# A change to a kernel

A Trainium2 kernel in raw Bass. Each change is traced through the code before it is run; then its result is given, and at the end why.

## The inputs

The reference program's inputs, by name, type and shape:

~~~text
x: float32 [4, 256, 256]
ctx_2048: float32 [4, 256, 256]
mask_Bx1xS2_ff0: float32 [4, 1, 256]
mask_BxSxS2_ff0: float32 [4, 256, 256]
L0_attn_Wq: float32 [256, 3072]
L0_attn_Wkv_a: float32 [256, 128]
L0_attn_kv_norm_w: float32 [64]
L0_attn_Wkv_b: float32 [64, 4096]
L0_attn_Wo: float32 [2048, 256]
L0_ffn_W: float32 [256, 256]
L0_ffn_gate_w: float32 [8, 256]
L0_ffn_A: float32 [8, 16, 256]
L0_ffn_B: float32 [8, 256, 16]
L1_attn_Wq: float32 [256, 2048]
L1_attn_Wk: float32 [256, 128]
L1_attn_Wv: float32 [256, 128]
L1_attn_Wo: float32 [2048, 256]
L1_xattn_Wq: float32 [256, 256]
L1_xattn_bq: float32 [256]
L1_xattn_Wkv: float32 [256, 512]
L1_xattn_bkv: float32 [512]
L1_xattn_Wp: float32 [256, 256]
L1_xattn_bp: float32 [256]
L1_ffn_lut: float32 [16]
L1_ffn_gate_idx: int32 [688, 256]
L1_ffn_up_idx: int32 [688, 256]
L1_ffn_down_idx: int32 [256, 688]
L2_attn_pre_norm_w: float32 [256]
L2_attn_w_a: float32 [256, 256]
L2_attn_w_i: float32 [256, 256]
L2_attn_w_v: float32 [256, 256]
L2_attn_out_proj_w: float32 [256, 256]
L2_attn_decay_bias: float32 [256]
L2_attn_ffn_norm_w: float32 [256]
L2_attn_w_gate_up: float32 [256, 2048]
L2_attn_w_down: float32 [1024, 256]
L2_xattn_w: float32 [256]
L2_xattn_u: float32 [256]
L2_ffn_gate_w: float32 [1024, 256]
L2_ffn_gate_b: float32 [1024]
L2_ffn_val_w: float32 [1024, 256]
L2_ffn_val_b: float32 [1024]
L2_ffn_out_w: float32 [256, 1024]
L2_ffn_out_b: float32 [256]
L3_attn_w_qkv: float32 [256, 768]
L3_attn_b_qkv: float32 [768]
L3_attn_w_out: float32 [256, 256]
L3_attn_b_out: float32 [256]
L3_xattn_wq: float32 [256, 256]
L3_xattn_bq: float32 [256]
L3_xattn_wk: float32 [256, 256]
L3_xattn_bk: float32 [256]
L3_xattn_wv: float32 [256, 256]
L3_xattn_bv: float32 [256]
L3_xattn_wo: float32 [256, 256]
L3_xattn_bo: float32 [256]
L3_ffn_W1: float32 [7, 256, 256]
L3_ffn_Wg: float32 [7, 256, 256]
L3_ffn_W2: float32 [7, 256, 256]
L3_ffn_Ws1: float32 [256, 256]
L3_ffn_Wsg: float32 [256, 256]
L3_ffn_Ws2: float32 [256, 256]
L3_ffn_gate_w: float32 [256, 7]
L3_ffn_gate_b: float32 [7]
L3_ffn_biases: float32 [7]
~~~

## The kernel

This version passes the check below. Parts that the changes do not touch are left out, as marked.

~~~python
import math
import numpy as np
import concourse.bass as bass
from concourse import mybir
from concourse.alu_op_type import AluOpType as ALU
ACT = mybir.ActivationFunctionType
AX = mybir.AxisListType
F32 = mybir.dt.float32
BF16 = mybir.dt.bfloat16
F16 = mybir.dt.float16
I16 = mybir.dt.int16
U8 = mybir.dt.uint8
I32 = mybir.dt.int32
U32 = mybir.dt.uint32
P = 128
NB, S, D = 4, 256, 256
TB = S // P
NT = NB * TB
CB = TB * D
KH = D // P
H = 16
# ... lines 22 to 30 left out
INTER = 688
LUT = 16
NJ1 = -(-INTER // P)
LUTC = 536
CHUNK = 64
FFN2 = 1024
HID2 = 1024
NE3, TOP3 = 7, 3
HG, GROUPS = 4, H // 4
UNITS = GROUPS * NB * 2
MEET = "meet"
class Signal:
    def __init__(self, nc, name, step=1):
        self.sem, self.step, self.n, self.at = nc.alloc_semaphore(name), step, 0, {}
    def up(self, *key):
        self.n += self.step
        if key:
            self.at[key] = self.n
        return self.sem, self.step
    def all(self, *key):
        self.at[key] = self.n
    def now(self):
        return self.sem, self.n
# ... lines 54 to 65 left out
        if asked and all(x is MEET for x in asked.values()):
# ... lines 67 to 77 left out
def products(t, out, pairs, start=True, stop=True):
    n = len(pairs)
    for i, (lhs_t, rhs) in enumerate(pairs):
        ins = t.matmul(out, lhs_t, rhs, start=start and i == 0, stop=stop and i == n - 1)
    return ins
def turns(t, ident, moves):
    for out, src in moves:
        ins = t.transpose(out, src, ident[0:src.shape[0], 0:src.shape[0]])
    return ins
class Cut:
    def __init__(self, region, at=0):
        self.region, self.at = region, at
    def take(self, cols, dt=F32):
# ... lines 91 to 95 left out
class Bank:
    def __init__(self, t):
        self.f = t[:, :]
        self.h = t[:, :].bitcast(BF16)
def build(nc, d, out):
    t, v, a, g, sp = nc.tensor, nc.vector, nc.scalar, nc.gpsimd, nc.sync
# ... lines 102 to 107 left out
    banks = [Bank(x[:, c * 512:(c + 1) * 512]) for x in pair for c in range(2)] + [Bank(x) for x in rest_]
    wide = [x[:, :] for x in pair]
    def sb(name, cols, dt=F32):
# ... lines 111 to 115 left out
    id_f = sb("identity", P)
# ... lines 117 to 120 left out
    xt = sb("normed_t", KH * NB * S)
# ... lines 122 to 125 left out
    big_b = sb("big_b", 4096)
    arena_a = sb("arena_a", 12544)
    arena_b = sb("arena_b", 10240)
    work = sb("work", 6272)
    lut_w = sb("lut_weights", 2 * KH * INTER + NJ1 * D)
    lut_v = sb("lut_values", LUT)
    def x_of(b):
        return x[:, b * CB:(b + 1) * CB]
    x8 = x.rearrange("p (t c) -> p t c", t=NT)
    def rows8(r):
        return r.rearrange("p (o c) -> p o c", o=1).broadcast_to([P, NT, r.shape[-1]])
    W = {}
# ... lines 138 to 186 left out
    stored = signal("store", 16)
    def load(n):
        up = loaded[n].up if n in loaded else None
# ... lines 190 to 253 left out
    ts, vs, as_, gs = signal("tensor_steps"), signal("vector_steps"), signal("scalar_steps"), signal("gpsimd_steps")
    normed_v, normed_a = signal("normed_by_vector"), signal("normed_by_scalar")
    turned, xt_v, xt_a = signal("normed_turned"), signal("normed_t_by_vector"), signal("normed_t_by_scalar")
    added = signal("residual_added")
    def xt_of(s, b):
        return (xt_a if b % 2 else xt_v, s, b)
    def lhs(x_t, i, k):
        return x_t[:, k * NB * S + i * P:k * NB * S + (i + 1) * P]
    def rsqrt(dst, src, tmp):
        v.wait_ge(*vs.now())
        v.tensor_scalar(dst.bitcast(I32), src.bitcast(I32), -0.5, float(0x5F3759DF), ALU.mult, ALU.add).then_inc(*vs.up())
        for _ in range(3):
            v.wait_ge(*vs.now())
            v.scalar_tensor_tensor(tmp, dst, -0.5, dst, ALU.mult, ALU.mult).then_inc(*vs.up())
# ... lines 268 to 270 left out
            v.scalar_tensor_tensor(dst, tmp, 1.5, dst, ALU.add, ALU.mult).then_inc(*vs.up())
# ... lines 272 to 278 left out
    def copied_t(b, src, half=False):
        return (xt.rearrange("p (k c) -> p k c", k=KH)[:, :, b * S:(b + 1) * S],
                src[:, 0:KH * S].rearrange("p (k c) -> p k c", k=KH))
    def norm_vector(s, nf, bank_of=None):
        norm_scale(s)
        for b in range(NB):
            i = 2 * b
            v.tensor_scalar(nf[:, i * D:(i + 1) * D], x[:, i * D:(i + 1) * D], mv[:, 2 * i:2 * i + 1], rs[:, i:i + 1],
                            ALU.subtract, ALU.mult).then_inc(*normed_v.up(s, b))
            if bank_of and b % 2 == 0:
                v.wait_ge(*(yield turned, s, b))
                v.tensor_copy(*copied_t(b, banks[bank_of(b)].f)).then_inc(*xt_v.up(s, b))
    def norm_scalar(s, nf, bank_of=None):
        nm = tiny[:, 0:8]
        a.wait_ge(*(yield vs, s, "scale"))
        for b in range(NB):
            i = 2 * b + 1
            a.activation(nf[:, i * D:(i + 1) * D], x[:, i * D:(i + 1) * D], ACT.Identity,
                         scale=rs[:, i:i + 1], bias=nm[:, i:i + 1]).then_inc(*normed_a.up(s, b))
            if bank_of and b % 2:
                a.wait_ge(*(yield turned, s, b))
                a.copy(*copied_t(b, banks[bank_of(b)].f)).then_inc(*xt_a.up(s, b))
# ... lines 301 to 308 stand in the diff
                t.wait_ge(*(yield xt_of(s, b - 2)))
            token_turns(banks[bank_of(b)].f, nf[:, b * CB:(b + 1) * CB], id_f).then_inc(*turned.up(s, b))
    def low(b):
        return b % 2
    def high(b):
# ... lines 314 to 319 left out
    def finish(s, b, y):
        v.tensor_tensor(x_of(b), y, x_of(b), ALU.add).then_inc(*added.up(s, b))
        v.wait_ge(*added.now())
        statistics(b)
    def meetings(n):
        for _ in range(n):
# ... lines 326 to 330 left out
    def lut_load(c):
        sp.dma_start(lut_i[c % 2], d["lut_idx"][:, c * LUTC:(c + 1) * LUTC]).then_inc(*chunk_in[c % 2].up(c))
# ... lines 333 to 357 left out
    def some(steps, n):
        for _ in range(n):
            answer = None
            while True:
                try:
                    asks = steps.send(answer)
                except StopIteration:
                    return
                if asks is None:
                    break
                answer = yield asks
# ... lines 369 to 376 left out
    class Attention:
        def __init__(self, s, dt, dv, scale, causal, outs=None, q_cols=0, depth=2, turned_in=None):
            w, st = Cut(work), Cut(small)
            self.s, self.dv, self.scale, self.causal = s, dv, scale, causal
            self.qt = [w.take(q_cols, dt) for _ in range(2)] if q_cols else None
            self.depth = depth
            self.eb = [w.take(512) for _ in range(2 * depth)]
            self.pt = [(turned_in or w).take(512) for _ in range(4)]
            self.oc = [w.take(TB * HG * dv) for _ in range(2)] if outs is None else outs
            self.mx, self.ls, self.rl = ([st.take(4) for _ in range(2)] for _ in range(3))
            self.kw = [P * (i + 1) if causal else S for i in range(TB)]
            self.ko = [0, self.kw[0]]
            self.blocks = [(i, j) for j in range(TB) for i in range(TB) if j * P < self.kw[i]]
            self.turn_no, self.bank01, self.emptied = 0, {}, []
# ... lines 391 to 399 left out
        _, b, p, m = unit(n)
# ... lines 401 to 410 left out
        _, b, p, m = unit(n)
# ... lines 412 to 501 left out
        for out_, lhs_t, rhs, first, last in moves:
# ... lines 503 to 526 left out
    def l0_attention():
# ... lines 528 to 536 left out
        nf = big_a[:, 0:NB * CB]
# ... lines 538 to 549 left out
        def tensor():
# ... lines 551 to 586 left out
            for n in range(UNITS + 8):
                if 0 <= n - 6 < UNITS:
                    yield from heads_tensor(A, n - 6, head_moves(n - 6))
                if n < UNITS and n % 2 == 0:
                    gg, b, _, m = unit(n)
                    for i in range(TB):
                        bank, empty = A.next_bank(("q", m, i), (vs, s, "rope2", m, i))
# ... lines 594 to 597 left out
                if 0 <= n - 2 < UNITS:
                    u = n - 2
                    _, b, p, m = unit(u)
                    bank, empty = A.next_bank(("qt", u), (q_t_v if u % 2 else q_t_a, s, u))
# ... lines 602 to 626 left out
        def vector():
# ... lines 628 to 649 left out
            back = lut_vector(chunks)
            for n in range(UNITS + 8):
# ... lines 652 to 656 left out
                if n < UNITS and n % 2 == 0:
                    _, b, _, m = unit(n)
                    q = qb[b % 2].rearrange("p (t h c) -> p t h c", t=TB, h=HG)
                    for i in range(TB):
                        v.wait_ge(*(yield q_lora, s, m, i))
                        bank = A.bank01["q", m, i]
# ... lines 663 to 723 left out
        def gpsimd():
# ... lines 725 to 737 left out
            back = lut_gpsimd(chunks)
# ... lines 739 to 774 left out
        v.tensor_reduce(largest, src, AX.X, ALU.max, apply_absolute_value=True).then_inc(*vs.up(s, "largest"))
# ... lines 776 to 806 left out
    def l0_cross():
        s = "l0x"
        nf = big_a[:, 0:NB * CB]
# ... lines 810 to 849 left out
        def scalar():
            yield from norm_scalar(s, nf)
            yield from cross_values_scalar(s)
            for b in range(NB):
                a.wait_ge(*(yield turned, s, b))
                a.copy(xqt.rearrange("p (k c) -> p k c", k=KH)[:, :, b * S:(b + 1) * S],
                       banks[b].h[:, 0:KH * S].rearrange("p (k c) -> p k c", k=KH)).then_inc(*xt_a.up(s, b))
# ... lines 857 to 864 left out
    class Gates:
        def __init__(self, c, lg, n, k, biases=None):
            self.lg, self.n, self.k, self.biases = lg, n, k, biases
            self.p, self.r, self.m8, self.i8, self.wm, self.eq = (c.take(NT * 8) for _ in range(6))
            self.iu = c.take(NT * 8, U32)
            self.mx, self.sm = c.take(NT), c.take(NT)
    def by_token(q):
        return q.rearrange("p (t c) -> p t c", c=8)
    def to_each(q, n):
        return bcast(q.rearrange("p (t o) -> p t o", o=1), n)
    def gates_vector(G_, s):
        n, t3 = G_.n, by_token
        p, sm, wm = G_.p, G_.sm, G_.wm
        v.wait_ge(*vs.now())
        if n < 8:
            v.memset(p, 0.0)
            v.memset(G_.r, -1e30)
# ... lines 882 to 887 stand in the diff
        v.reciprocal(sm, sm).then_inc(*vs.up())
        v.wait_ge(*vs.now())
        v.tensor_tensor(t3(p)[:, :, 0:n], t3(p)[:, :, 0:n], to_each(sm, n), ALU.mult).then_inc(*vs.up())
        v.wait_ge(*vs.now())
        r = p
        if G_.biases is not None:
# ... lines 894 to 899 stand in the diff
        for i in range(NT):
# ... lines 901 to 906 stand in the diff
            v.tensor_tensor(t3(G_.eq if j else wm), i3, t3(G_.i8)[:, :, j:j + 1].broadcast_to([P, NT, 8]), ALU.is_equal).then_inc(*vs.up())
            if j:
                v.wait_ge(*vs.now())
                v.tensor_tensor(wm, wm, G_.eq, ALU.add).then_inc(*vs.up())
        v.wait_ge(*vs.now())
        v.tensor_tensor(wm, wm, p, ALU.mult).then_inc(*vs.up())
        v.wait_ge(*vs.now())
        v.tensor_reduce(sm, t3(wm), AX.X, ALU.add).then_inc(*vs.up())
        v.wait_ge(*vs.now())
        v.reciprocal(sm, sm).then_inc(*vs.up())
        v.wait_ge(*vs.now())
        v.tensor_tensor(t3(wm), t3(wm), to_each(sm, 8), ALU.mult).then_inc(*vs.up())
        v.wait_ge(*vs.now())
    def gates_scalar(G_, s):
        a.wait_ge(*(yield vs, s, "logits"))
        p3 = by_token(G_.p)[:, :, 0:G_.n]
        a.activation(p3, p3, ACT.Exp).then_inc(*as_.up(s, "exp"))
    def l0_ffn():
# ... lines 925 to 929 left out
        G_ = Gates(w, lg, E0, 2)
        nf = big_a[:, 0:NB * CB]
        hb = [banks[2 + b].f[:, 0:TB * GW].rearrange("p (t c) -> p t c", t=TB) for b in range(NB)]
        def tensor():
# ... lines 934 to 936 left out
            for b in range(NB):
                t.wait_ge(*(yield xt_of(s, b)))
                for i in range(TB):
                    ins = products(t, hb[b][:, i, :], [(lhs(xt, b * TB + i, k), W["ag2"][:, k * GW:(k + 1) * GW]) for k in range(KH)])
                ins.then_inc(*ts.up(s, "low", b))
            for b in range(1, NB):
                yield from cross_keys_tensor(s, b)
            for b in range(NB + 1):
                if b < NB:
# ... lines 946 to 948 left out
                    else:
                        t.wait_ge(*(yield xt_of(s, b + 2)))
                    turns(t, id_f, [(banks[b % 2].f[:, i * P:(i + 1) * P], hw[b % 2][:, i * P:(i + 1) * P])
                                    for i in range(TB)]).then_inc(*ts.up(s, "turned", b))
                if b:
                    c = b - 1
                    t.wait_ge(*(yield as_, s, "hwt", c))
                    if c >= 2:
                        t.wait_ge(*(yield added, s, c - 2))
                    else:
                        t.wait_ge(*(yield as_, s, "k", c + 2))
                    for i in range(TB):
                        ins = products(t, banks[6 + c % 2].f[:, i * D:(i + 1) * D],
                                       [(lhs(xt, c * TB + i, k), W["w2"][:, k * D:(k + 1) * D]) for k in range(KH)] +
# ... lines 963 to 965 left out
        def vector():
            yield from norm_vector(s, nf, low)
# ... lines 968 to 974 stand in the diff
                if b < NB:
                    if b >= 2:
                        v.wait_ge(*(yield ts, s, "turned", b - 2))
                    for i in range(TB):
                        ins = v.tensor_tensor(hw[b % 2][:, i * P:(i + 1) * P].rearrange("p (e r) -> p e r", e=E0),
                                              hb[b][:, i, 0:P].rearrange("p (e r) -> p e r", e=E0),
                                              bcast(G_.wm[:, (b * TB + i) * 8:(b * TB + i + 1) * 8].rearrange("p (e o) -> p e o", o=1), R0), ALU.mult)
# ... lines 982 to 986 left out
        def scalar():
# ... lines 988 to 992 left out
            for b in range(NB):
                a.wait_ge(*(yield ts, s, "turned", b))
                if b >= 2:
                    a.wait_ge(*(yield ts, s, "out", b - 2))
                a.copy(hwt[b % 2], banks[b % 2].f[:, 0:TB * P]).then_inc(*as_.up(s, "hwt", b))
# ... lines 998 to 1004 left out
    def l1_attention():
# ... lines 1006 to 1008 left out
        nf, c2 = big_a[:, 0:NB * CB], Cut(big_a, NB * CB)
# ... lines 1010 to 1019 left out
        def tensor():
# ... lines 1021 to 1034 left out
            for n in range(UNITS + 6):
                if 0 <= n - 4 < UNITS:
                    yield from heads_tensor(A, n - 4, head_moves(n - 4))
                if n < UNITS and n % 2 == 0:
                    gg, b, _, m = unit(n)
                    for hp in range(HG // 2):
                        bank, empty = A.next_bank(("q", m, hp), (q_lora, s, m, hp))
# ... lines 1042 to 1066 left out
        def vector():
# ... lines 1068 to 1072 left out
            back = lut_vector(chunks)
# ... lines 1074 to 1107 left out
        def gpsimd():
            yield MEET
            back = lut_gpsimd(chunks)
# ... lines 1111 to 1125 left out
    def l1_cross():
# ... lines 1127 to 1136 left out
        nf = ca.take(NB * CB)
# ... lines 1138 to 1161 left out
        def value_keys(c, z):
            first = c + z // 2 * 256 + z % 2
# ... lines 1164 to 1166 left out
        def at(n):
# ... lines 1168 to 1218 left out
        def vector():
# ... lines 1220 to 1263 left out
            for n in range(N + 14):
# ... lines 1265 to 1278 left out
                if (i := ended_at(n - 13)) is not None:
                    v.wait_ge(*(yield gs, s, "bias", i))
                    v.wait_ge(*(yield out_made, s, i))
                    x_i = x[:, i * D:(i + 1) * D]
# ... lines 1283 to 1332 left out
        def gpsimd():
# ... lines 1334 to 1348 left out
            for n in range(N):
# ... lines 1350 to 1354 left out
                if n % H == 4:
                    x_i = x[:, n // H * D:(n // H + 1) * D]
                    g.tensor_tensor(x_i, x_i, W["bp4"], ALU.add).then_inc(*gs.up(s, "bias", n // H))
# ... lines 1358 to 1381 left out
        return tensor, vector, scalar, gpsimd, sync
    hid_gate, hid_up = signal("gates_projected"), signal("ups_projected")
    silued, gated_ = signal("gates_silued"), signal("hidden_gated")
# ... lines 1385 to 1488 stand in the diff
        def sync():
            load(6)
            yield MEET
        return tensor, vector, scalar, gpsimd, sync
    def l2_attention():
        s = "l2a"
        nf, hn = big_a[:, 0:NB * CB], big_a[:, NB * CB:]
        states = big_b[:, 0:NB * KH * S]
        c = Cut(arena_b)
        buf = [[c.take(1024), c.take(512), c.take(512), big_b[:, 2048 + 512 * i:2560 + 512 * i]] for i in range(NB)]
        mask01, junk = work[:, 2048:2560], work[:, 2560:2560 + D]
# ... lines 1500 to 1508 stand in the diff
                ins = v.scalar_tensor_tensor(hn[:, c_], nf[:, c_], r[:, i:i + 1], weight, ALU.mult, ALU.mult)
            return ins
# ... lines 1511 to 1518 stand in the diff
                elif part == "ffn":
# ... lines 1520 to 1525 stand in the diff
                t.wait_ge(*(yield xt_a, s, "rec", b))
                for j, bank in enumerate((banks[b % 2], banks[2 + b % 2], banks[4 + b])):
                    if b >= 2 and j < 2:
                        t.wait_ge(*(yield as_, s, "z", b - 2, j))
                    if b >= 2 and j == 2:
                        t.wait_ge(*(yield xt_a, s, "rec", b))
                    for k2 in range(KH):
                        ins = products(t, bank.f[:, k2 * S:(k2 + 1) * S],
# ... lines 1534 to 1536 left out
            for b in range(NB):
# ... lines 1538 to 1540 left out
                    t.wait_ge(*(yield vs, s, "x1", b - 2))
                st = states[:, b * 512:(b + 1) * 512]
                for i in range(TB):
# ... lines 1544 to 1553 stand in the diff
            v.tensor_tensor(var, rs, rs, ALU.mult).then_inc(*vs.up())
            v.wait_ge(*vs.now())
            v.tensor_tensor(var, var, mv.rearrange("p (t k) -> p t k", k=2)[:, :, 1], ALU.mult).then_inc(*vs.up())
# ... lines 1557 to 1585 left out
            for n in range(NB + 1):
# ... lines 1587 to 1606 left out
                if n:
                    b = n - 1
                    xs = nf[:, b * CB:(b + 1) * CB]
                    v.wait_ge(*(yield ts, s, "out", b))
                    v.tensor_tensor(xs, banks[6 + b % 2].f, xs, ALU.add).then_inc(*vs.up(s, "x1", b))
            v.wait_ge(*(yield as_, s, "squares"))
            v.tensor_scalar(ssq, ssq, 1.0 / D, 1e-6, ALU.mult, ALU.add).then_inc(*vs.up())
            rsqrt(r2, ssq, tiny[:, 72:80])
            v.wait_ge(*vs.now())
            v.wait_ge(*(yield turned, s, "rec", NB - 1))
# ... lines 1617 to 1623 stand in the diff
            for b in range(NB):
                yield from scaled_turn_scalar("rec", b)
            a.wait_ge(*(yield vs, s, "bias"))
            for b in range(NB):
                z = buf[b][0]
# ... lines 1629 to 1654 left out
            for b in range(NB):
                u_ = buf[b][1]
# ... lines 1657 to 1660 left out
                    if i:
                        a.wait_ge(*as_.now())
                    a.activation(junk, nf[:, i * D:(i + 1) * D], ACT.Square, accum_out=ssq[:, i:i + 1]).then_inc(*as_.up())
# ... lines 1664 to 1670 stand in the diff
            g.wait_ge(*gs.now())
            g.memset(mask01.rearrange("p (c i) -> p c i", i=CHUNK)[:, :, 0:1], 0.0).then_inc(*gs.up(s, "mask"))
            for b in range(NB):
                z, u_, _, _ = buf[b]
# ... lines 1675 to 1685 left out
    def l2_cross():
        s = "l2x"
        BIG = -1.0e38
        nf = big_a[:, 0:NB * CB]
        c = Cut(arena_a)
        buf = [[*(c.take(KH * (S + 1)) for _ in range(3)), *(c.take(512) for _ in range(6))] for _ in range(2)]
# ... lines 1692 to 1825 left out
    def quantise(dst, src, inv, tmp, hi=127.0):
# ... lines 1827 to 1863 left out
        v.tensor_scalar(dst, tmp, -1.0, None, ALU.max).then_inc(*vs.up(s, "weights", n))
# ... lines 1865 to 1867 left out
        nf = big_b[:, 0:NB * CB]
# ... lines 1869 to 1967 left out
                    v.tensor_scalar(hq[i % 3], rnd[i % 2], MAGIC, 127.0, ALU.subtract, ALU.min).then_inc(*vs.up(s, "hidden", i))
# ... lines 1969 to 2021 left out
        def __init__(self, A, s_, qx, kx, tmp, outs):
            self.A, self.s_, self.qx, self.kx, self.tmp = A, s_, qx, kx, tmp
            self.outs = outs.rearrange("p (b t c) -> p b t c", b=NB, t=TB)
# ... lines 2025 to 2062 left out
        _, b, p, m = unit(u)
        bank, empty = A.next_bank(("qt", u), (q_t_v if u % 2 else q_t_a, A.s, u))
# ... lines 2065 to 2148 left out
    def l3_attention():
        s = "l3a"
        nf = big_a[:, 0:NB * CB]
# ... lines 2152 to 2159 left out
        neg, later, later_i = c.take(2 * P), c.take(2 * P), c.take(2 * P, I32)
# ... lines 2161 to 2228 left out
        def masked_maxima(u):
            for hh in range(2):
                m, bank = A.mx[u % 2][:, 2 * hh:2 * hh + 2], score_bank(u, hh)
# ... lines 2232 to 2337 left out
    def l3_cross():
        s, so = "l3x", "l3x_out"
        nf = big_a[:, 0:NB * CB]
# ... lines 2341 to 2360 left out
        def project_tensor(m):
            gg, b = m // 4, m % 4
            bank, empty = A.next_bank(("q", m), (vs, s, "keys", m))
# ... lines 2364 to 2454 left out
        def scalar():
            for n in range(2):
                a.wait_ge(*(yield ts, s, "scales", n))
                a.activation(swb[n], banks[2 + n].f[:, 0:D], ACT.Copy, scale=1.0 if n else HD ** -0.5).then_inc(*as_.up())
                a.wait_ge(*(yield ts, s, "weights", n))
                a.copy(wqt[n], banks[4 + n].h[:, 0:512]).then_inc(*as_.up())
# ... lines 2461 to 2487 left out
    def l3_ffn():
        s = "l3f"
        w = Cut(work)
# ... lines 2491 to 2588 stand in the diff
    stages = [f() for f in STAGES]
    def setup_tensor():
        yield MEET
        yield MEET
    def setup_vector():
        v.wait_ge(*(yield base_in, "all"))
        v.tensor_copy(id_b, id_f).then_inc(*vs.up())
        v.tensor_copy(id_16, id_f).then_inc(*vs.up())
# ... lines 2597 to 2600 left out
    def setup_gpsimd():
        g.memset(ones, 1.0).then_inc(*gs.up())
        g.memset(lut_w, 0.0).then_inc(*gs.up())
# ... lines 2604 to 2606 left out
    def setup_sync():
        for b in range(NB):
            sp.dma_start(x_of(b).rearrange("p (t f) -> p t f", t=TB), d["x"][b].rearrange("(t p) f -> p t f", p=P)).then_inc(*base_in.up())
        sp.dma_start(id_f, d["identity"]).then_inc(*base_in.up())
# ... lines 2611 to 2631 left out
        for *_, gpsimd, _ in stages:
            yield from gpsimd()
    def sync_program():
# ... lines 2635 to 2642 stand in the diff
def layouts(i):
    def kp(w):
        k, n = w.shape
        return w.reshape(k // P, P, n).transpose(1, 0, 2).reshape(P, -1)
# ... lines 2647 to 2649 left out
    r["identity"] = np.eye(P, dtype=np.float32)
# ... lines 2651 to 2672 left out
    r["L0_ffn_ag"] = kp(np.concatenate([i["L0_ffn_A"].reshape(E0 * R0, D), i["L0_ffn_gate_w"]], 0).T)
    r["L0_ffn_b"] = i["L0_ffn_B"].transpose(0, 2, 1).reshape(E0 * R0, D)
    r["L1_wq"] = by_group(i["L1_attn_Wq"])
    r["L1_wkv"] = kp(np.concatenate([i["L1_attn_Wk"], i["L1_attn_Wv"]], 1))
    r["L1_wo"] = kp(i["L1_attn_Wo"])
    r["L1x_wq"] = kp(i["L1_xattn_Wq"])
    r["L1x_wkv"] = kp(i["L1_xattn_Wkv"])
# ... lines 2680 to 2688 stand in the diff
    r["L2_wd"] = kp(i["L2_attn_w_down"])
    r["L2_db"] = i["L2_attn_decay_bias"].reshape(KH, P).T
    r["L2x_wu"] = np.concatenate([i["L2_xattn_w"].reshape(KH, P).T, i["L2_xattn_u"].reshape(KH, P).T], 1)
    r["L2f_gv"] = np.concatenate([kp(i["L2_ffn_gate_w"].T), kp(i["L2_ffn_val_w"].T)], 1)
    r["L2f_o"] = kp(i["L2_ffn_out_w"].T)
    r["L2f_gvb"] = np.concatenate([i["L2_ffn_gate_b"], i["L2_ffn_val_b"]])
# ... lines 2695 to 2704 left out
    wg = np.concatenate([i["L3_ffn_Wg"], i["L3_ffn_Wsg"][None]], 0)
# ... lines 2706 to 2725 left out
~~~

## The check

Each version is built for the chip and then run in the instruction-level simulator with its race detector on. The run must end, and the outputs must be finite and agree with the reference within bounds. A version can fail by a data race, a semaphore race, a deadlock, NaN or inf, wrong values, a read of memory that it has not written, or a refusal by the build. The simulator fills memory that was never written with NaN and refuses most reads of bytes that still belong to an earlier tile.

## Change 1, to the kernel above

~~~diff
--- before.py
+++ after.py
@@ -301,8 +301,8 @@
     def token_turns(ps, src, ident):
         return turns(t, ident, [(ps[:, k * S + i * P:k * S + (i + 1) * P], src[:, i * D + k * P:i * D + (k + 1) * P])
                                 for i in range(TB) for k in range(KH)])
-    def norm_tensor(s, nf, bank_of):
-        for b in range(NB):
+    def norm_tensor(s, nf, bank_of, batches=range(NB)):
+        for b in batches:
             t.wait_ge(*(yield normed_v, s, b))
             t.wait_ge(*(yield normed_a, s, b))
             if b >= 2:
@@ -882,6 +882,7 @@
         v.tensor_reduce(G_.mx, t3(G_.lg)[:, :, 0:n], AX.X, ALU.max).then_inc(*vs.up())
         v.wait_ge(*vs.now())
         v.tensor_tensor(t3(p)[:, :, 0:n], t3(G_.lg)[:, :, 0:n], to_each(G_.mx, n), ALU.subtract).then_inc(*vs.up(s, "logits"))
+        yield None
         v.wait_ge(*(yield as_, s, "exp"))
         v.tensor_reduce(sm, t3(p)[:, :, 0:n], AX.X, ALU.add).then_inc(*vs.up())
         v.wait_ge(*vs.now())
@@ -894,6 +895,7 @@
             r = G_.r
             v.tensor_tensor(t3(r)[:, :, 0:n], t3(p)[:, :, 0:n], rows8(G_.biases), ALU.add).then_inc(*vs.up())
             v.wait_ge(*vs.now())
+        yield None
         for i in range(NT):
             v.max(G_.m8[:, 8 * i:8 * i + 8], r[:, 8 * i:8 * i + 8]).then_inc(*vs.up())
         v.wait_ge(*vs.now())
@@ -901,6 +903,8 @@
             v.max_index(G_.iu[:, 8 * i:8 * i + 8], G_.m8[:, 8 * i:8 * i + 8], r[:, 8 * i:8 * i + 8]).then_inc(*vs.up())
         v.wait_ge(*vs.now())
         v.tensor_copy(G_.i8, G_.iu).then_inc(*vs.up())
+        yield None
+        v.wait_ge(*vs.now())
         i3 = iota8.rearrange("p (o c) -> p o c", o=1).broadcast_to([P, NT, 8])
         for j in range(G_.k):
             v.wait_ge(*vs.now())
@@ -968,7 +972,7 @@
             for b in range(NB):
                 v.wait_ge(*(yield ts, s, "low", b))
                 v.tensor_copy(lg[:, b * 16:(b + 1) * 16].rearrange("p (t c) -> p t c", t=TB), hb[b][:, :, P:]).then_inc(*vs.up())
-            yield from gates_vector(G_, s)
+            yield from some(gates_vector(G_, s), 4)
             v.tensor_scalar(G_.wm, G_.wm, LORA_ALPHA, None, ALU.mult).then_inc(*vs.up())
             v.wait_ge(*vs.now())
             for b in range(NB + 1):
@@ -1385,104 +1389,109 @@
     h_in_psum, h_t_v, h_t_a = signal("hidden_turned"), signal("hidden_t_by_vector"), signal("hidden_t_by_scalar")
     down_made = signal("down_products")
     class Gated:
-        def __init__(self, s, gate, up, n, down, hid):
-            self.s, self.gate, self.up, self.n, self.down, self.hid = s, gate, up, n, down, hid
-            self.half = n // 2
-            self.nj = -(-n // P)
-            self.widths = [min(P, n - j * P) for j in range(self.nj)]
-            self.parts = [range(j, min(self.nj, j + 4)) for j in range(0, self.nj, 4)]
-            self.bufs = [work[:, i * 512:(i + 1) * 512] for i in range(4)]
-    def gated_tensor(F, ready):
-        for n in range(NT + 2):
-            if n < NT:
-                for c in range(2):
-                    for bank, w_, done, emptied in ((banks[2 * c], F.gate, hid_gate, silued), (banks[2 * c + 1], F.up, hid_up, gated_)):
-                        t.wait_ge(*(yield ready(n // TB)))
-                        if n:
-                            t.wait_ge(*(yield emptied, F.s, n - 1, c))
-                        products(t, bank.f[:, 0:F.half], [(lhs(xt, n, k), w_(k, c)) for k in range(KH)]).then_inc(*done.up(F.s, n, c))
-            if 0 <= n - 1 < NT:
-                i = n - 1
-                for c, js in enumerate(F.parts):
-                    t.wait_ge(*(yield gated_, F.s, i, 1))
-                    if i:
-                        t.wait_ge(*(yield (h_t_a if c else h_t_v), F.s, i - 1))
-                    turns(t, id_f, [(banks[4 + c].f[0:F.widths[j], (j - js[0]) * P:(j - js[0] + 1) * P], F.hid[i % 4][:, j * P:j * P + F.widths[j]])
-                                    for j in js]).then_inc(*h_in_psum.up(F.s, i, c))
-            if 0 <= n - 2 < NT:
-                i = n - 2
-                b = i // TB
-                if i % TB == 0 and b >= 2:
-                    t.wait_ge(*(yield added, F.s, b - 2))
-                for c, js in enumerate(F.parts):
-                    t.wait_ge(*(yield (h_t_a if c else h_t_v), F.s, i))
-                    buf = F.bufs[(2 * i + c) % 4]
-                    ins = products(t, banks[6 + b % 2].f[:, i % TB * D:(i % TB + 1) * D],
-                                   [(buf[0:F.widths[j], (j - js[0]) * P:(j - js[0] + 1) * P], F.down(j)) for j in js],
-                                   start=c == 0, stop=c == len(F.parts) - 1)
-                ins.then_inc(*down_made.up(F.s, i))
-    def hidden_turned(F, i, c):
-        js = F.parts[c]
-        full = len([j for j in js if F.widths[j] == P])
-        src, dst = banks[4 + c].f, F.bufs[(2 * i + c) % 4]
-        out_ = [(dst[:, 0:full * P], src[:, 0:full * P])] if full else []
-        return out_ + [(dst[0:F.widths[j], (j - js[0]) * P:(j - js[0] + 1) * P], src[0:F.widths[j], (j - js[0]) * P:(j - js[0] + 1) * P])
-                       for j in js if F.widths[j] != P]
-    def gated_vector(F):
-        for n in range(NT + 3):
-            if n < NT:
-                for c in range(2):
-                    o = F.hid[n % 4][:, c * F.half:(c + 1) * F.half]
-                    v.wait_ge(*(yield silued, F.s, n, c))
-                    v.wait_ge(*(yield hid_up, F.s, n, c))
-                    v.tensor_tensor(o, o, banks[2 * c + 1].f[:, 0:F.half], ALU.mult).then_inc(*gated_.up(F.s, n, c))
-            if 0 <= n - 1 < NT:
-                i = n - 1
-                v.wait_ge(*(yield h_in_psum, F.s, i, 0))
-                if i >= 2:
-                    v.wait_ge(*(yield down_made, F.s, i - 2))
-                for dst, src in hidden_turned(F, i, 0):
-                    ins = v.tensor_copy(dst, src)
-                ins.then_inc(*h_t_v.up(F.s, i))
-            if 0 <= n - 2 < NT and (n - 2) % TB == TB - 1:
-                b = (n - 2) // TB
-                v.wait_ge(*(yield down_made, F.s, n - 2))
-                finish(F.s, b, banks[6 + b % 2].f)
-    def gated_scalar(F):
-        for n in range(NT + 1):
-            if n < NT:
-                for c in range(2):
-                    a.wait_ge(*(yield hid_gate, F.s, n, c))
-                    if n >= 4:
-                        a.wait_ge(*(yield h_in_psum, F.s, n - 4, len(F.parts) - 1))
-                    a.activation(F.hid[n % 4][:, c * F.half:(c + 1) * F.half], banks[2 * c].f[:, 0:F.half], ACT.Silu).then_inc(*silued.up(F.s, n, c))
-            if 0 <= n - 1 < NT:
-                i = n - 1
-                a.wait_ge(*(yield h_in_psum, F.s, i, 1))
-                if i >= 2:
-                    a.wait_ge(*(yield down_made, F.s, i - 2))
-                for dst, src in hidden_turned(F, i, 1):
-                    ins = a.copy(dst, src)
-                ins.then_inc(*h_t_a.up(F.s, i))
+        def __init__(self, s, per, groups, gates, ups, pieces, hid, down, batch, turned, emptied):
+            self.s, self.per, self.groups, self.n = s, per, groups, per * groups
+            self.gates, self.ups, self.pieces, self.hid, self.down = gates, ups, pieces, hid, down
+            self.batch, self.turned, self.emptied = batch, turned, emptied
+        def hidden(self, q):
+            g, m = q // self.per, q % self.per
+            return self.hid[g % len(self.hid)][:, m * 512:(m + 1) * 512]
+    def of_batch(b, k):
+        return xt[:, k * NB * S + b * S:k * NB * S + (b + 1) * S]
+    def gated_tensor(F, between):
+        for q in range(F.n + 1):
+            if q < F.n:
+                g = q // F.per
+                b = F.batch(g)
+                if q % F.per == 0:
+                    t.wait_ge(*(yield F.turned(b)))
+                if q >= 3:
+                    t.wait_ge(*(yield gated_, F.s, q - 3))
+                for c, w_ in enumerate(F.gates(q)):
+                    ins = products(t, banks[q % 3 * 2].f[0:w_(0).shape[1], c * S:(c + 1) * S], [(w_(k), of_batch(b, k)) for k in range(KH)])
+                ins.then_inc(*hid_gate.up(F.s, q))
+                for c, w_ in enumerate(F.ups(q)):
+                    ins = products(t, banks[q % 3 * 2 + 1].f[0:w_(0).shape[1], c * S:(c + 1) * S], [(w_(k), of_batch(b, k)) for k in range(KH)])
+                ins.then_inc(*hid_up.up(F.s, q))
+                yield from between(q)
+            if q and q % F.per == 0:
+                g = q // F.per - 1
+                t.wait_ge(*(yield gated_, F.s, q - 1))
+                t.wait_ge(*(yield F.emptied(g)))
+                hid = F.hid[g % len(F.hid)]
+                for i in range(TB):
+                    ins = products(t, banks[6 + g % 2].f[:, i * D:(i + 1) * D],
+                                   [(hid[r, j * S + i * P:j * S + (i + 1) * P], w_) for j, (r, w_) in enumerate(F.down(g))])
+                ins.then_inc(*down_made.up(F.s, g))
+    def gated_vector(F, evacuate, between):
+        for q in range(F.n + 2):
+            if q < F.n:
+                o, up = F.hidden(q), banks[q % 3 * 2 + 1].f
+                v.wait_ge(*(yield silued, F.s, q))
+                v.wait_ge(*(yield hid_up, F.s, q))
+                for cols, _, r in F.pieces(q):
+                    ins = v.tensor_tensor(o[r, cols], o[r, cols], (banks[q % 3 * 2].f if r.start else up)[r, cols], ALU.mult)
+                ins.then_inc(*gated_.up(F.s, q))
+                yield from between(q)
+            if q > F.per and (q - 1) % F.per == 0:
+                g = (q - 1) // F.per - 1
+                v.wait_ge(*(yield down_made, F.s, g))
+                yield from evacuate(g)
+    def gated_scalar(F, between):
+        for q in range(F.n):
+            g = q // F.per
+            a.wait_ge(*(yield hid_gate, F.s, q))
+            if g >= len(F.hid) and q % F.per == 0:
+                a.wait_ge(*(yield down_made, F.s, g - len(F.hid)))
+            for cols, src, dst in F.pieces(q):
+                ins = a.activation(F.hidden(q)[dst, cols], banks[q % 3 * 2].f[src, cols], ACT.Silu)
+            ins.then_inc(*silued.up(F.s, q))
+            yield from between(q)
+    def nothing(q):
+        yield from ()
+    ALL = slice(0, P)
+    BOTH = [(slice(0, 2 * S), ALL, ALL)]
     def l1_ffn():
         s = "l1f"
-        wg = lut_w[:, 0:2 * KH * INTER].rearrange("p (k c) -> p k c", k=KH)
+        wgu = lut_w[:, 0:2 * KH * INTER].rearrange("p (k c) -> p k c", k=KH)
         wd = lut_w[:, 2 * KH * INTER:]
-        HI = INTER // 2
         nf = big_a[:, 0:NB * CB]
-        F = Gated(s, lambda k, c: wg[:, k, c * HI:(c + 1) * HI], lambda k, c: wg[:, k, INTER + c * HI:INTER + (c + 1) * HI], INTER,
-                  lambda j: wd[0:min(P, INTER - j * P), j * D:(j + 1) * D], [big_b[:, i * INTER:(i + 1) * INTER] for i in range(4)])
+        TAIL = 64
+        FULL = INTER - TAIL
+        blocks = [slice(j * P, min(FULL, (j + 1) * P)) for j in range(NJ1 - 1)]
+        last = blocks[-1].stop - blocks[-1].start
+        upper = slice(P - TAIL, P)
+        def weight(at, r):
+            return lambda k: wgu[:, k, at + r.start:at + r.stop]
+        def gates(q):
+            own = [weight(0, r) for r in blocks] + [weight(0, slice(FULL, FULL + 2 * TAIL))]
+            return own[q % 3 * 2:q % 3 * 2 + 2]
+        def ups(q):
+            return [weight(INTER + TAIL, r) for r in blocks[q % 3 * 2:q % 3 * 2 + 2]]
+        def pieces(q):
+            return BOTH if q % 3 < 2 else [(slice(0, S), slice(0, last), slice(0, last)), (slice(S, 2 * S), slice(0, TAIL), upper)]
+        def down(g):
+            return [(slice(0, r.stop - r.start), wd[0:r.stop - r.start, j * D:(j + 1) * D]) for j, r in enumerate(blocks)] + \
+                   [(upper, wd[upper, (NJ1 - 1) * D:])]
+        F = Gated(s, NJ1 // 2, NB, gates, ups, pieces, [big_b[:, i * NJ1 * S:(i + 1) * NJ1 * S] for i in range(2)], down, lambda g: g,
+                  lambda b: xt_of(s, b), lambda g: (added, s, g - 2) if g >= 2 else xt_of(s, g + 2))
         def tensor():
-            yield from norm_tensor(s, nf, high)
-            yield from gated_tensor(F, lambda b: xt_of(s, b))
+            def later(q):
+                if q == 0:
+                    yield from norm_tensor(s, nf, high, range(2, NB))
+            yield from norm_tensor(s, nf, high, range(2))
+            yield from gated_tensor(F, later)
             yield MEET
         def vector():
+            def evacuate(b):
+                finish(s, b, banks[6 + b % 2].f)
+                yield from ()
             yield from norm_vector(s, nf, high)
-            yield from gated_vector(F)
+            yield from gated_vector(F, evacuate, nothing)
             yield MEET
         def scalar():
             yield from norm_scalar(s, nf, high)
-            yield from gated_scalar(F)
+            yield from gated_scalar(F, nothing)
             yield MEET
         def gpsimd():
             yield MEET
@@ -1500,9 +1509,13 @@
         ndb, var, r_ = tiny[:, 250:252], tiny[:, 32:40], tiny[:, 40:48]
         ssq, r2 = tiny[:, 56:64], tiny[:, 64:72]
         CLIP = -math.log(1e-10)
-        F = Gated(s, lambda k, c: W["wgu6"][:, k * 2048 + c * 512:k * 2048 + (c + 1) * 512],
-                  lambda k, c: W["wgu6"][:, k * 2048 + FFN2 + c * 512:k * 2048 + FFN2 + (c + 1) * 512], FFN2,
-                  lambda j: W["wd6"][:, j * D:(j + 1) * D], [arena_b[:, i * FFN2:(i + 1) * FFN2] for i in range(4)])
+        NI = FFN2 // (2 * P)
+        def weights(at, q):
+            return [lambda k, j=2 * (q % NI) + c: W["wgu6"][:, k * 2 * FFN2 + at + j * P:k * 2 * FFN2 + at + (j + 1) * P] for c in range(2)]
+        F = Gated(s, NI, NB, lambda q: weights(0, q), lambda q: weights(FFN2, q), lambda q: BOTH,
+                  [arena_b[:, i * NI * 512:(i + 1) * NI * 512] for i in range(2)],
+                  lambda g: [(ALL, W["wd6"][:, j * D:(j + 1) * D]) for j in range(FFN2 // P)], lambda g: g,
+                  lambda b: (xt_a, s, "ffn", b), lambda g: (added, s, g - 2) if g >= 2 else (xt_a, s, "ffn", g + 2))
         def scaled_vector(b, r, weight):
             for i in range(b * TB, (b + 1) * TB):
                 c_ = slice(i * D, (i + 1) * D)
@@ -1511,8 +1524,8 @@
         def scaled_turn_scalar(part, b):
             a.wait_ge(*(yield turned, s, part, b))
             a.copy(*copied_t(b, banks[6 + b % 2].f)).then_inc(*xt_a.up(s, part, b))
-        def scaled_tensor(part):
-            for b in range(NB):
+        def scaled_tensor(part, batches=range(NB)):
+            for b in batches:
                 t.wait_ge(*(yield vs, s, part, b))
                 if b >= 2:
                     t.wait_ge(*(yield xt_a, s, part, b - 2))
@@ -1520,6 +1533,9 @@
                     t.wait_ge(*(yield vs, s, "x1", b + 2))
                 token_turns(banks[6 + b % 2].f, hn[:, b * CB:(b + 1) * CB], id_f).then_inc(*turned.up(s, part, b))
         def tensor():
+            def later(q):
+                if q == 0:
+                    yield from scaled_tensor("ffn", range(2, NB))
             yield from scaled_tensor("rec")
             t.wait_ge(*(yield loaded[6], "all"))
             for b in range(NB):
@@ -1544,10 +1560,13 @@
                     ins = products(t, banks[6 + b % 2].f[:, i * D:(i + 1) * D],
                                    [(st[:, k * S + i * P:k * S + (i + 1) * P], W["wop6"][:, k * D:(k + 1) * D]) for k in range(KH)])
                 ins.then_inc(*ts.up(s, "out", b))
-            yield from scaled_tensor("ffn")
-            yield from gated_tensor(F, lambda b: (xt_a, s, "ffn", b))
+            yield from scaled_tensor("ffn", range(2))
+            yield from gated_tensor(F, later)
             yield MEET
         def vector():
+            def evacuate(b):
+                finish(s, b, banks[6 + b % 2].f)
+                yield from ()
             v.wait_ge(*(yield loaded[6], "all"))
             v.tensor_scalar(ndb, W["db6"], -1.0, None, ALU.mult).then_inc(*vs.up(s, "bias"))
             yield from norm_vector(s, nf)
@@ -1617,7 +1636,7 @@
             for b in range(NB):
                 scaled_vector(b, r2, W["fn6"]).then_inc(*vs.up(s, "ffn", b))
             v.wait_ge(*(yield gs, s, "x"))
-            yield from gated_vector(F)
+            yield from gated_vector(F, evacuate, nothing)
             yield MEET
         def scalar():
             yield from norm_scalar(s, nf)
@@ -1664,7 +1683,7 @@
             as_.all(s, "squares")
             for b in range(NB):
                 yield from scaled_turn_scalar("ffn", b)
-            yield from gated_scalar(F)
+            yield from gated_scalar(F, nothing)
             yield MEET
         def gpsimd():
             g.memset(mask01, 1.0).then_inc(*gs.up())
@@ -2491,98 +2510,69 @@
         lg = w.take(NT * 8)
         G_ = Gates(w, lg, NE3, TOP3, W["bi11"])
         nf = big_a[:, 0:NB * CB]
-        hid, ht = [big_b[:, i * 512:(i + 1) * 512] for i in range(4)], [big_b[:, 2048 + i * 512:2048 + (i + 1) * 512] for i in range(4)]
-        lb = banks[2].f[:, 0:NT * 8].rearrange("p (t c) -> p t c", t=NT)
+        lb = banks[7].f[:, 0:NT * 8].rearrange("p (t c) -> p t c", t=NT)
         lg3 = by_token(lg)
-        EU = 2 * NT * 2
-        def experts(n):
-            half, i, q = n // 16, n // 2 % NT, n % 2
-            return i, q, [4 * half + 2 * q + c for c in range(2)], half
+        NX = NE3 + 1
+        def expert(g):
+            return (g - 1) % NX
+        def weights(at, q):
+            first = expert(q) * 1024 + at
+            return [lambda k, c=c: W["w11a"][:, first + k * 512 + c * P:first + k * 512 + (c + 1) * P] for c in range(2)]
+        def emptied(g):
+            if g >= 2:
+                return added, s, g - 2
+            return (vs, s, "logits_read") if g else xt_of(s, 2)
+        F = Gated(s, 1, NB * NX, lambda q: weights(0, q), lambda q: weights(D, q), lambda q: BOTH, [big_b[:, i * 512:(i + 1) * 512] for i in range(4)],
+                  lambda g: [(ALL, W["w11b"][:, expert(g) * 512 + k * D:expert(g) * 512 + (k + 1) * D]) for k in range(KH)],
+                  lambda g: g // NX, lambda b: xt_of(s, b), emptied)
         def tensor():
-            yield from norm_tensor(s, nf, low)
+            def later(q):
+                if q == 0:
+                    yield from norm_tensor(s, nf, high, range(2, NB))
+                if q == 1:
+                    t.wait_ge(*(yield xt_of(s, 2)))
+                    t.wait_ge(*(yield xt_of(s, 3)))
+                    for i in range(NT):
+                        ins = products(t, lb[:, i, 0:NE3], [(lhs(xt, i, k), W["gw11"][:, k * NE3:(k + 1) * NE3]) for k in range(KH)])
+                    ins.then_inc(*ts.up(s, "logits"))
+            yield from norm_tensor(s, nf, high, range(2))
             t.wait_ge(*(yield loaded[11], "all"))
-            for i in range(NT):
-                t.wait_ge(*(yield xt_of(s, i // TB)))
-                ins = products(t, lb[:, i, 0:NE3], [(lhs(xt, i, k), W["gw11"][:, k * NE3:(k + 1) * NE3]) for k in range(KH)])
-            ins.then_inc(*ts.up(s, "logits"))
-            yield MEET
-            for n in range(EU + 3):
-                if n < EU:
-                    i, q, es, _ = experts(n)
-                    for c, e in enumerate(es):
-                        if n >= 2:
-                            t.wait_ge(*(yield gated_, s, n - 2, c))
-                        products(t, banks[2 * (n % 2) + c].f, [(lhs(xt, i, k), W["w11a"][:, e * 1024 + k * 512:e * 1024 + (k + 1) * 512])
-                                                               for k in range(KH)]).then_inc(*hid_gate.up(s, n, c))
-                if 0 <= n - 2 < EU:
-                    u = n - 2
-                    t.wait_ge(*(yield gated_, s, u, 1))
-                    if u >= 2:
-                        t.wait_ge(*(yield (h_t_a if u % 2 else h_t_v), s, u - 2))
-                    turns(t, id_f, [(banks[4 + u % 2].f[:, j * P:(j + 1) * P], hid[u % 4][:, j * P:(j + 1) * P]) for j in range(4)]).then_inc(*h_in_psum.up(s, u))
-                if 0 <= n - 3 < EU:
-                    u = n - 3
-                    i, q, es, half = experts(u)
-                    t.wait_ge(*(yield (h_t_a if u % 2 else h_t_v), s, u))
-                    if q == 0 and u >= 4:
-                        t.wait_ge(*(yield added, s, u - 3))
-                    products(t, banks[6 + i % 2].f[:, 0:D], [(ht[u % 4][:, (c * KH + k) * P:(c * KH + k + 1) * P], W["w11b"][:, e * 512 + k * D:e * 512 + (k + 1) * D])
-                                                             for c, e in enumerate(es) for k in range(KH)], start=q == 0, stop=q == 1).then_inc(*down_made.up(s, u))
-            yield MEET
+            yield from gated_tensor(F, later)
         def vector():
-            yield from norm_vector(s, nf, low)
-            v.wait_ge(*(yield ts, s, "logits"))
+            back = gates_vector(G_, s)
+            def shares(q):
+                if q == 1:
+                    v.wait_ge(*(yield ts, s, "logits"))
+                    v.tensor_tensor(lg3[:, :, 0:NE3], lb[:, :, 0:NE3], rows8(W["gb11"]), ALU.add).then_inc(*vs.up(s, "logits_read"))
+                    yield from some(back, 1)
+                if q == 2:
+                    yield from some(back, 3)
+            def evacuate(g):
+                b, e = g // NX, expert(g)
+                y = banks[6 + g % 2].f
+                if e == NE3:
+                    v.tensor_tensor(x_of(b), y, x_of(b), ALU.add).then_inc(*added.up(s, g))
+                else:
+                    v.wait_ge(*(yield added, s, g - 1))
+                    for i in range(TB):
+                        x_i = x[:, (b * TB + i) * D:(b * TB + i + 1) * D]
+                        ins = v.scalar_tensor_tensor(x_i, y[:, i * D:(i + 1) * D], G_.wm[:, 8 * (b * TB + i) + e:8 * (b * TB + i) + e + 1], x_i, ALU.mult, ALU.add)
+                    ins.then_inc(*added.up(s, g))
+            yield from norm_vector(s, nf, high)
             v.wait_ge(*(yield loaded[11], "all"))
-            v.tensor_tensor(lg3[:, :, 0:NE3], lb[:, :, 0:NE3], rows8(W["gb11"]), ALU.add).then_inc(*vs.up())
-            yield from gates_vector(G_, s)
-            v.memset(by_token(G_.wm)[:, :, NE3:8], 1.0).then_inc(*vs.up())
-            yield MEET
-            for n in range(EU + 3):
-                if n < EU:
-                    i, q, es, _ = experts(n)
-                    for c, e in enumerate(es):
-                        o = hid[n % 4][:, c * D:(c + 1) * D]
-                        v.wait_ge(*(yield silued, s, n, c))
-                        v.scalar_tensor_tensor(o, o, G_.wm[:, 8 * i + e:8 * i + e + 1], banks[2 * (n % 2) + c].f[:, D:2 * D], ALU.mult, ALU.mult).then_inc(*gated_.up(s, n, c))
-                if 0 <= n - 2 < EU and n % 2 == 0:
-                    u = n - 2
-                    v.wait_ge(*(yield h_in_psum, s, u))
-                    if u >= 4:
-                        v.wait_ge(*(yield down_made, s, u - 4))
-                    v.tensor_copy(ht[u % 4], banks[4].f).then_inc(*h_t_v.up(s, u))
-                if 0 <= n - 3 < EU and (n - 3) % 2:
-                    u = n - 3
-                    i, q, es, half = experts(u)
-                    xs = x[:, i * D:(i + 1) * D]
-                    v.wait_ge(*(yield down_made, s, u))
-                    if half:
-                        v.wait_ge(*(yield added, s, u - 16))
-                    v.tensor_tensor(xs, banks[6 + i % 2].f[:, 0:D], xs, ALU.add).then_inc(*added.up(s, u))
-            yield MEET
+            yield from gated_vector(F, evacuate, shares)
         def scalar():
-            yield from norm_scalar(s, nf, low)
-            yield from gates_scalar(G_, s)
-            yield MEET
-            for n in range(EU + 2):
-                if n < EU:
-                    for c in range(2):
-                        a.wait_ge(*(yield hid_gate, s, n, c))
-                        if n >= 4:
-                            a.wait_ge(*(yield h_in_psum, s, n - 4))
-                        a.activation(hid[n % 4][:, c * D:(c + 1) * D], banks[2 * (n % 2) + c].f[:, 0:D], ACT.Silu).then_inc(*silued.up(s, n, c))
-                if 0 <= n - 2 < EU and n % 2:
-                    u = n - 2
-                    a.wait_ge(*(yield h_in_psum, s, u))
-                    if u >= 4:
-                        a.wait_ge(*(yield down_made, s, u - 4))
-                    a.copy(ht[u % 4], banks[5].f).then_inc(*h_t_a.up(s, u))
-            yield MEET
+            def between(q):
+                if q == 2:
+                    yield from gates_scalar(G_, s)
+            yield from norm_scalar(s, nf, high)
+            yield from gated_scalar(F, between)
         def gpsimd():
-            yield MEET
-            yield MEET
+            yield from ()
         def sync():
-            yield MEET
-            yield MEET
+            for b in range(NB):
+                sp.wait_ge(*(yield added, s, b * NX + NX - 1))
+                sp.dma_start(out[b].rearrange("(t p) f -> p t f", p=P), x_of(b).rearrange("p (t f) -> p t f", t=TB)).then_inc(*stored.up())
         return tensor, vector, scalar, gpsimd, sync
     STAGES = [l0_attention, l0_cross, l0_ffn, l1_attention, l1_cross, l1_ffn,
               l2_attention, l2_cross, l2_ffn, l3_attention, l3_cross, l3_ffn]
@@ -2635,8 +2625,6 @@
         yield from setup_sync()
         for *_, sync in stages:
             yield from sync()
-        for b in range(NB):
-            sp.dma_start(out[b].rearrange("(t p) f -> p t f", p=P), x_of(b).rearrange("p (t f) -> p t f", t=TB)).then_inc(*stored.up())
         sp.wait_ge(*stored.now())
     emit([tensor_program(), vector_program(), scalar_program(), gpsimd_program(), sync_program()],
          lambda: nc.multi_engine_barrier(everyone))
@@ -2680,9 +2668,9 @@
     r["L1x_wp"] = kp(i["L1_xattn_Wp"])
     r["L1x_bk"] = i["L1_xattn_bkv"][:D]
     r["L1x_bv"] = i["L1_xattn_bkv"][D:].reshape(KH, P).T
-    down = i["L1_ffn_down_idx"].T
-    down = np.concatenate([down, np.zeros((NJ1 * P - INTER, D), down.dtype)], 0)
-    r["lut_idx"] = np.concatenate([kp(np.concatenate([i["L1_ffn_gate_idx"].T, i["L1_ffn_up_idx"].T], 1)), kp(down)], 1)
+    down, up = i["L1_ffn_down_idx"].T, i["L1_ffn_up_idx"].T
+    down = np.concatenate([down[:-64], np.zeros((NJ1 * P - INTER, D), down.dtype), down[-64:]], 0)
+    r["lut_idx"] = np.concatenate([kp(np.concatenate([i["L1_ffn_gate_idx"].T, up[:, -64:], up[:, :-64]], 1)), kp(down)], 1)
     r["L2_waiv"] = np.concatenate([kp(i["L2_attn_w_a"]), kp(i["L2_attn_w_i"]), kp(i["L2_attn_w_v"])], 1)
     r["L2_wop"] = kp(i["L2_attn_out_proj_w"])
     r["L2_wgu"] = kp(i["L2_attn_w_gate_up"])
~~~

### Trace

1. The diff, in order.
 - `norm_tensor` takes `batches`.
 - `gates_vector` gains three `yield None` and one wait. `l0_ffn` drives it with `some(..., 4)`.
 - `Gated` and its three loops are rewritten. Hidden values are now made transposed, in banks 0 to 5; the down product uses banks 6 and 7.
 - `l1_ffn` gets new slices of `lut_w` and of `big_b`.
 - `l2_attention` gets `F` over `arena_b`, and its "ffn" turns are split.
 - `l3_ffn` is rebuilt on `Gated`, with logits in bank 7, no MEET, and stores from its `sync`.
 - The stores leave `sync_program`.
 - `lut_idx` is reordered.

2. Segments of `gates_vector`. Three `yield None` make four segments. `some(...,4)` in `l0_ffn` runs three to a None and the fourth to StopIteration, so it finishes. In `l3_ffn`, `some(back, 1)` then `some(back, 3)` also covers four, resuming with `send(None)`. The second segment ends behind `v.wait_ge(*vs.now())`; the third ends on the `i8` copy, and the new wait after it orders its readers. The first ends at "logits", and the next begins with the wait on "exp". Nothing is lost at the seams.

3. Layout of the L1 weights. `NJ1` = 6, FULL = 624, and `blocks` are four of 128 and one of 112. Gate columns fill 0:688, then `up[:, -64:]` fills 688:752, then the other 624 fill 752:1376. `weight(0, slice(624, 752))` therefore gives gate tail in rows 0:64 and up tail in rows 64:128. `weight(INTER + TAIL, r)` starts at 752, so its last block ends at 1376 = 2*688. Down rows: 624 + 80 zeros + 64 = 768, with the tail at 704:768, which is partitions 64:128 of block 5. `wd[upper, 5 * D:]` reads that, and block 4 reads rows 512:624. Total columns are 2752 + 1536 = 4288 = 8 * 536. The indices agree.

4. Are the shorter pieces read only where written? At q%3 = 2 the gate bank holds [0:112, 0:256] and [0:128, 256:512]; the up bank holds [0:112, 0:256]. ACT writes hidden 0:112, and from source rows 0:64 writes destination rows 64:128. Vector multiplies 0:112 by the up bank and 64:128 by the gate bank, because `r.start` is nonzero. Each has one PSUM input, and input and output start together at 0 or 64. The down pairs read `hid[0:112, 4*S...]` and `hid[upper, 5*S...]`: only written rows. The unwritten 112:128 and lower 0:64 are never read.

5. Does the K = 64 tail matmul at row 64 break the bank? The Trainium skill's PSUM page warns of two row tiles of one tiling mode writing one bank. Here the neighbours cover rows 0:112 or 0:128, sharing rows 64 upward with the tail, so the two are not disjoint row tiles; the TensorE page also states matmuls start and complete in program order. Each `products` group finishes before the next `start` in its bank, so clearing bits does not spoil a finished sum.

6. Banks 0 to 5. For q = 0, 1, 2 the pairs are (0,1), (2,3), (4,5); q = 3 returns to (0,1) after `gated_` q-3 = 0. Vector increments that after waiting `silued`, so both ACT and Vector have finished with the pair. At q = 11 the pair is (4,5) and the wait is `gated_` 8. Vector's extra read of the gate bank precedes the same increment.

7. Banks 6 and 7 in L1. Turns of batches 0, 1 go first; `later(0)` turns 2, 3 after `xt_of` 0, 1. Down g = 0 waits `xt_of(s, 2)`, g = 1 waits `xt_of(s, 3)`, g = 2 waits `added` 0, g = 3 waits `added` 1. The body of `high` is left out; the old and new waits treat it as 6 + b % 2. Vector evacuates at q = 4, 7, 10, 13 and `range(14)` reaches 13, so all four groups are finished. Hidden buffers: 2 * 1536 = 3072 of 4096 columns; ACT waits `down_made` g-2 at q = 6 and 9.

8. Deadlock at the split norm? Vector's `norm_vector` waits `turned` 2 and ACT's waits `turned` 3 before either enters its gated loop. Tensor issues q = 0 with only `xt_of` 0 needed, then `later(0)`, which needs norms 2, 3 and copies 0, 1. None of these awaits the gated loop. At q = 3 Tensor waits `gated_` 0, by then reachable. The cycle does not exist.

9. L2. NI = 4, hidden buffers 2 * 2048 = 4096 columns, the same span of `arena_b` as the old four of 1024. Weight offsets run k*2048 + at + j*128, j = 0 to 7, and hidden block j lies at j*256. Does ACT's early silu, q = 0 to 2, overwrite `buf[0]` (z, then u at 1024:1536) under GpSimd? Vector's wait on `gs` "x" gates only q = 3 onward. ACT's q = 0 follows `xt_a` "ffn" 0, which follows `vs` "ffn" and the x1 results. GpSimd's lines on z and u are partly left out; the printed flow puts states, "out" and x1 after them, and nothing printed shows a later use. Banks 4 and 5 are first rewritten after that same chain. Bank 6 + g%2 waits `xt_a` "ffn" g+2 for g = 0 and 1, and `added` g-2 for g = 2 and 3.

10. L3, trips. `expert(0)` = 7, then 0 to 6; g = 8 gives 7 again, batch 1. Tensor: q = 0 then turns 2, 3; q = 1, then logits in bank 7 behind `xt_of` 2 and 3, then down g = 0 in bank 6; q = 2, then down g = 1 in bank 7 behind "logits_read". Vector: at q = 1 `logits_read` and segment one; at q = 2 it awaits "exp", which ACT issues after silu 2, then `evacuate(0)`. Tensor's down g = 2 at q = 3 waits `added` 0. Everything awaited is issued earlier. The last trip is q = 33 with g = 31, and Tensor's q = 32 supplies it.

11. L3 values. `evacuate(1)` comes at q = 3, after the gates end on their wait, so `G_.wm` is ready. Column 7 of `wm` is never read, so losing its memset does no harm. Scaling after the down product equals scaling the hidden value, by linearity. Each accumulation into x waits `added` g-1; each batch starts with plain x, whose norm readers precede `down_made`. Four hidden slots wait `down_made` g-4.

12. Stores. `sync` waits `added` b*8+7 (7, 15, 23, 31), each the last write of that batch. The final wait on `stored.now()` still covers all four. All five L3 programs have zero MEETs, so barrier counts match.

13. The riskiest access is ACT's early write into `buf[0]`'s span in L2, closed by ACT's path through `xt_a` "ffn" and x1; next is bank 7's logits, closed by "logits_read". No fault was found in the printed lines; the forecast is a pass, with residual doubt over omitted GpSimd lines and the shifted-partition pieces.

Verdict before the run: it passes the check (chance of passing: 86 in 100).

### Result

The version passed the check. It also gave the right result on a Trainium2 chip.

## Why change 1 passed

A near version failed with a data race:

~~~text
PsumBankConflict: PSUM bank conflict (core 0): Activation READ(bank7) and the earlier PE WRITE(bank7) both use PSUM bank 7, partitions 0-31, and nothing orders them: the earlier instruction is PE instruction #5975 and engine Activation is only synchronized with PE instructions through #5965.
Prior Instruction I-20337 :  PE Matmult out=[dt.float32@bank7_set:[[512, 128], [1, 7]]] in=[dt.float32@arena_a_set+12295:[[12544, 128], [1, 7]], dt.float32@normed_t_set+1024:[[2048, 128], [1, 128]]] start_tensor_calc=False stop_tensor_calc=True tile_size=(128, 128) tile_position=(0, 0) 
[cut]
~~~

From that version to this one:

~~~diff
--- before.py
+++ after.py
@@ -2531,6 +2531,7 @@
                     yield from norm_tensor(s, nf, high, range(2, NB))
                 if q == 1:
+                    t.wait_ge(*(yield xt_of(s, 2)))
+                    t.wait_ge(*(yield xt_of(s, 3)))
                     for i in range(NT):
-                        t.wait_ge(*(yield xt_of(s, i // TB)))
                         ins = products(t, lb[:, i, 0:NE3], [(lhs(xt, i, k), W["gw11"][:, k * NE3:(k + 1) * NE3]) for k in range(KH)])
                     ins.then_inc(*ts.up(s, "logits"))
~~~

In `l3_ffn` the logits share bank 7 with the turned values of batch 3. `later(0)` turns batches 2 and 3, and ACT then runs `a.copy(*copied_t(b, banks[bank_of(b)].f))` for batch 3. `later(1)` writes the logits into `lb`, a view of `banks[7]`. What keeps the copy's bank free of Tensor writes is `t.wait_ge(*(yield xt_of(s, 3)))` before the loop. For batch 3, `xt_of` is `xt_a`, which that copy increments.

The near version waited inside the loop with `xt_of(s, i // TB)`. At i = 0 that asks only for batch 0, and batch 3 is asked for only at i = 6. Its message names a Tensor write to bank 7 of 7 columns at the bank's start, reading `normed_t_set+1024`: token tile 0 with k = 1, since NB * S is 1024. The other side is an Activation read of bank 7, likely the copy for batch 3. Nothing ordered them, so logits could also overwrite values not yet copied.

The message gives the checker's rule, that two engines' uses of one bank and quadrant must be ordered. The Trainium skill's PSUM page supports it, saying such a collision raises an error and colliding reads mostly get wrong data.

The trace in hindsight. The forecast was right. Step 10 has the deciding fact, "logits in bank 7 behind `xt_of` 2 and 3", but does not say which read it protects. Step 13 is incomplete in "next is bank 7's logits, closed by "logits_read"": that signal only holds the g = 1 down product until Vector has read the logits. The logits write over batch 3's turned values is closed by the wait on `xt_of(s, 3)`. Step 7 rested on the left-out body of `high`; the near message's Activation read of bank 7 fits 6 + b % 2. Step 9 rested on partly left-out GpSimd lines. Step 11 is too wide in "Column 7 of `wm` is never read": `gates_vector` itself reads all eight columns, as in `v.tensor_reduce(sm, t3(wm), AX.X, ALU.add)`; only after the gates end, where the old memset stood, does nothing read it. The passing run settles the doubts over those lines and over the shifted-partition pieces, and the chip run gave the right result too.

To carry over. When a product is moved into a PSUM bank that another engine may still be copying out of, check that the wait before the first matmul asks for the last batch held in that bank. A wait on the batch which that matmul reads does not free the bank, unless that batch is also the last one held in it or the wait also covers the copy of that last one.
